# A change to a kernel

A Trainium2 kernel in raw Bass. Each change is traced through the code before it is run; then its result is given, and at the end why.

## The kernel

This version passes the check below. Parts that the changes do not touch are left out, as marked.

~~~python
# ... lines 1 to 3 stand in the diff
ALU = mybir.AluOpType
ACT = mybir.ActivationFunctionType
AX = mybir.AxisListType
F32 = mybir.dt.float32
F32R = mybir.dt.float32r
BF16 = mybir.dt.bfloat16
ds = bass.ds
P = 128
B, L, D = 2, 2048, 256
TOK = B * L
KD = D // P
TPB = 4
BT = TPB * P
NBLK = TOK // BT
NBB = NBLK // B
# ... lines 19 to 25 left out
HEADS, HD = 16, 16
GH = 4
NG = HEADS // GH
NGB = B * NG
# ... lines 30 to 40 left out
NE, FFN = 8, 512
# ... lines 42 to 45 left out
        self.eng, self.sem, self.start, self.n = eng, sem, 0, 0
# ... lines 47 to 57 left out
def front(nc, A, M):
    with ExitStack() as ctx:
        def sb(name, shape, dt=F32):
            return ctx.enter_context(nc.sbuf_tensor(name, shape, dt))
        def sem(name):
            return nc.alloc_semaphore(name)
        NXN = 3
        OWN = 3
        x_in = sb("f_x", [P, NBLK, TPB, D])
        xn = [sb(f"f_xn{s}", [P, TPB, D]) for s in range(NXN)]
# ... lines 68 to 71 left out
        rs = sb("f_rs", [P, NBLK, TPB])
# ... lines 73 to 78 left out
        aug_r = sb("f_augr", [P, NAUG], F32R)
# ... lines 80 to 82 left out
        part = [sb(f"f_part{i}", [P, BT]) for i in range(2)]
        tr = [[M["ps"][2 * i + k] for k in range(KD)] for i in range(2)]
        bu = [M["ps"][4 + i] for i in range(2)]
        ident, xnT, f2, pw, r1, r2 = M["ident"], M["xnT"], M["f2"], M["pw"], M["r1"], M["r2"]
        s_const, s_params = sem("front_consts_loaded"), sem("front_params_loaded")
        s_x = M["s_moved"]
# ... lines 89 to 98 stand in the diff
            with nc.allow_non_contiguous_dma(reason="a vector, one feature per partition"):
                eng.dma_start(dst, src).then_inc(done, 16)
        @block.sync
        def _(sp):
# ... lines 103 to 109 left out
            for dst, src in ((M["wa"][:, :, :], A["w_qkv"].rearrange("(k p) m -> p k m", p=P)),
# ... lines 111 to 113 left out
                sp.dma_start(dst, src).then_inc(M["s_mid_weights"], 16)
# ... lines 115 to 122 stand in the diff
            ch = Chain(pool, s_pool)
            pool.dma_start(ident[:, :], A["c_ident"]).then_inc(s_const, 16)
# ... lines 125 to 166 left out
        C = {n: cf[:, i:i + 1] for i, n in enumerate(
            ("e", "e1", "step", "G", "A", "sg", "S", "iS", "s2", "al", "z", "th", "c1", "c2"))}
        @block.scalar
        def _(act):
# ... lines 171 to 186 left out
            def take(n):
                b, at = n // NBB, n % NBB * BT
                for k in range(KD):
                    act.wait_ge(s_tr, n * KD + k + 1)
                    nc.scalar.activation(xnT[:, b, k, at:at + BT], tr[n % 2][k][:, :], ACT.Copy).then_inc(s_xnT, 1)
                act.wait_ge(s_bu, n + 1)
# ... lines 193 to 199 stand in the diff
# ... lines 200 to 231 left out
        def _(dve):
# ... lines 233 to 258 left out
            ch.did(v.tensor_scalar(C["A"], par[:, 2:3], 0.0, None, ALU.max))
# ... lines 260 to 265 left out
            ch.did(v.tensor_scalar(C["S"], C["sg"], 1.0, None, ALU.add))
# ... lines 267 to 273 left out
            ch.did(v.tensor_copy(pw[:, 0, 2:3], C["iS"]))
            ch.settle()
# ... lines 276 to 282 stand in the diff
            dve.sem_inc(s_step, 1)
# ... lines 284 to 339 left out
    for name, shape in (("c_mat", [P, D]), ("w_raw", [P, KD, D]), ("wa", [P, KD, 3 * D]), ("ba", [P, 4]),
                        ("bv", [P, D]), ("wb", [P, KD, 2 * D + 3 * KV * HD]), ("cos", [P, L]), ("sin", [P, L]),
                        ("cols", [P, KD, 4])):
        M[name] = ctx.enter_context(nc.sbuf_tensor("m_" + name, shape, F32))
# ... lines 344 to 347 left out
    at = HALF * j + n * HD
# ... lines 349 to 353 left out
        at = HALF * j + n * HD
# ... lines 355 to 357 left out
    at = HALF * j + DOTS
# ... lines 359 to 361 left out
    at, heads = HALF * j + DOTS, slice(j * PAIRS, (j + 1) * PAIRS)
# ... lines 363 to 365 left out
        def sb(name, shape, dt=F32):
            return ctx.enter_context(nc.sbuf_tensor(name, shape, dt))
        def sem(name):
            return nc.alloc_semaphore(name)
        ps, ident, xnT, y = M["ps"], M["ident"], M["xnT"], M["f2"]
        x_in = [sb(f"m_x{s}", [P, TPB, D]) for s in range(2)]
        x1 = [sb(f"m_x1{s}", [P, TPB, D]) for s in range(2)]
# ... lines 373 to 385 left out
        rs = sb("m_rs", [P, 2, TPB])
# ... lines 387 to 395 left out
        part = [sb(f"m_part{m}", [P, 2, BT], F32R) for m in range(NS)]
        s_w = M["s_mid_weights"]
        s_y, s_term = sem("mid_y_ready"), sem("mid_carried")
        s_x = [sem(f"mid_x_loaded{s}") for s in range(2)]
# ... lines 400 to 406 left out
        s_hi, s_xf, s_lo = sem("mid_high_part"), sem("mid_rope_ready"), sem("mid_low_part")
        s_va = sem("mid_v_ready")
        s_st = [sem(f"mid_rows_stored{s}") for s in range(2)]
        s_pst, s_vst = M["s_moved"][:NS], M["s_moved"][NS]
        s_ms, s_rsd = sem("mid_mean_square"), sem("mid_rms_ready")
        s_dve, s_act, s_zero = sem("mid_dve"), sem("mid_act"), sem("mid_zeroed")
        x_d = A["x"].rearrange("b (n p) d -> p (b n) d", p=P)
        x1_d = M["x1_d"].rearrange("(n p) d -> p n d", p=P)
        xn_d = M["xn_d"].rearrange("(n p) d -> p n d", p=P)
# ... lines 416 to 619 left out
                def high(m):
                    n = P if m < 6 else KV * HD
                    if m < 4:
                        act.wait_ge(s_pr, blk * 13 + (m + 1))
                    else:
                        act.wait_ge(s_xf, blk * 3 + (m - 3))
                    act.wait_ge(s_pst[m], blk * 16 + 16)
                    if m < 4:
                        sc.activation(part[m][:, 0, :], ps[BANK[m]][:, :], ACT.Identity,
                                      bias=ba[:, m:m + 1]).then_inc(s_hi, 1)
                    else:
                        sc.activation(part[m][0:n, 0, :], xf[(blk % 2 * NS + m) % 2][0:n, :], ACT.Copy).then_inc(s_hi, 1)
# ... lines 632 to 765 left out
STEPS = 2 * NGB
QB = 512
NQB = L // QB
# ... lines 769 to 771 left out
NPB = 16
# ... lines 773 to 805 left out
    last = [(what, k) for what, k in work if k < whole[what]]
    return first, work, last
def slot_table(work):
    at, held = {}, []
# ... lines 810 to 817 left out
def attention(nc, A, M):
    FILL = 2
    with ExitStack() as ctx:
        def sb(name, shape, dt=F32):
            return ctx.enter_context(nc.sbuf_tensor(name, shape, dt))
        def sem(name):
            return nc.alloc_semaphore(name)
        ps, ident = M["ps"], M["ident"]
# ... lines 826 to 837 left out
        zeros = sb("a_zeros", [P, FILL, DR])
        numbers = sb("a_numbers", [P, TOK // P])
# ... lines 840 to 844 left out
# ... lines 845 to 851 stand in the diff
        s_mr = [sem(f"att_max_rows_stored{i}") for i in range(NQB)]
        s_sc = sem("att_pair_scored")
# ... lines 854 to 858 left out
        s_os = [sem(f"att_rows_stored{i}") for i in range(2)]
        s_dve = sem("att_dve")
        BEFORE, WORK, LAST = orders()
# ... lines 862 to 868 stand in the diff
# ... lines 869 to 922 left out
        def _(sp):
# ... lines 924 to 946 left out
            def step(t):
                tb = t - NGB if t >= NGB else t
                b, g = tb // NG, tb % NG
                ao = M["ao_d"][t // NGB].rearrange("(k p) c -> p k c", p=P)
                for what, n in work_of(t):
                    if what == "rows":
                        rows(t, n)
                    elif what == "turn":
                        sp.wait_ge(s_te, t * NQB + (n + 1 + TE0))
# ... lines 956 to 974 stand in the diff
            def parts(t, n):
                high, low = (mpart[:, :, c, :].rearrange("p j (h k) -> p j h k", h=PAIRS) for c in range(2))
                top = row_top[:, :, :].rearrange("p (j h) k -> p j h k", j=2)
                pool.wait_ge(s_top, t * NQB + (n + 1 + TOP0))
# ... lines 979 to 985 stand in the diff
            for i in range(STEPS * FILLS, HSROWS // P // FILL):
                empty_rows(i)
            def step(t):
                for what, n in work_of(t):
                    if what == "rows":
                        parts(t, n)
                    elif what == "score" and (n - SLEAD) % LOAD_EVERY == 1 and (
                            n - SLEAD) // LOAD_EVERY < len(LOADS) and t + 2 < STEPS:
                        pool.wait_ge(s_pv, t * NGR + PV0)
                        pool.wait_ge(s_sc, t * NSP + n)
                        load(pool, t + 2, LOADS[(n - SLEAD) // LOAD_EVERY])
                    elif what == "score" and (n - SLEAD) % FILL_EVERY == 4:
                        empty_rows(t * FILLS + (n - SLEAD) // FILL_EVERY)
# ... lines 999 to 1158 left out
            def step(t):
                work = work_of(t)
                slot_of = slot_table(work)[0]
                for what, n in work:
                    if what == "score":
                        exponentials(t, n, slot_of[what, n])
                    elif what == "rows":
                        rows(t, n, slot_of[what, n] % RING)
                    elif what == "value":
                        qb, kt, _ = SCORES[n * PAIRS]
                        if kt == 4 * qb + 3:
                            act.wait_ge(s_tt, t * NQB + (qb - 2 + 1 + TT0))
                            act.wait_ge(s_pv, t * NGR + (n + 1 + PV0))
                            nc.scalar.activation(o_sb[qb % 2][:, :], ps_o[:, :], ACT.Copy).then_inc(s_oe, 1)
# ... lines 1173 to 1175 left out
        def _(dve):
# ... lines 1177 to 1200 left out
            def step(t):
                work = work_of(t)
                slot_of = slot_table(work)[0]
                for what, n in work:
                    if what == "max":
                        max_pair(t, n, [(slot_of[what, n] + j) % RING for j in range(2)])
                    elif what == "turn":
                        turned = ps[slot_of[what, n] % RING].rearrange("p (j h c) -> p j h c", j=4, h=GH)
                        dve.wait_ge(s_te, t * NQB + (n + TE0))
                        dve.wait_ge(s_tt, t * NQB + (n + 1 + TT0))
                        ch.did(v.reciprocal(rec[:, :, :], turned[:, :, :, HD]))
                        ch.settle()
                        dve.wait_ge(s_os[n % 2], t * (NQB // 2 * 16) + (n // 2 * 16 + 16))
                        v.tensor_tensor(o_row[n % 2][:, :, :].rearrange("p j (h c) -> p j h c", h=GH),
                                        turned[:, :, :, 0:HD],
                                        rec[:, :, :].unsqueeze(3).to_broadcast([P, 4, GH, HD]), ALU.mult
# ... lines 1217 to 1222 stand in the diff
DR = D + 2
HSROWS = NE * TOK + NE * TR
def after(nc, A, M, out):
    with ExitStack() as ctx:
        def sb(name, shape, dt=F32):
            return ctx.enter_context(nc.sbuf_tensor(name, shape, dt))
# ... lines 1229 to 1249 stand in the diff
        first = sb("p_first", [P, TPB])
# ... lines 1251 to 1255 left out
        odds = sb("p_odds", [P, NBLK, TPB])
        den = sb("p_den", [P, TPB])
# ... lines 1258 to 1263 left out
        ids = sb("p_ids", [P, TOK // P])
# ... lines 1265 to 1267 left out
        need, end, count = (sb(f"p_{n}", [P, NE]) for n in ("need", "end", "count"))
# ... lines 1269 to 1277 stand in the diff
        s_h, s_ht, s_hT = sem("post_h_ready"), sem("post_h_turned"), sem("post_hT_ready")
        s_lt, s_lc, s_lx, s_lg = (sem("post_logits_transposed"), sem("post_logits_copied"),
                                  sem("post_logits_turned"), sem("post_logits_ready"))
        s_hk = sem("post_h_kept")
# ... lines 1282 to 1288 stand in the diff
        out_v = out.rearrange("(n p) d -> p n d", p=P)
        w13_d = A["w13"].rearrange("e (k p) m -> p e k m", p=P)
# ... lines 1291 to 1293 left out
        def _(sp):
            def load(n):
                s = n % 2
                for tile, d in zip((ao[0][s], ao[1][s], x1[s], xn[s]), rows):
                    sp.dma_start(tile[:, :, :], d[:, n * TPB:(n + 1) * TPB, :]).then_inc(s_in[s], 16)
            def store(n):
                sp.dma_start(out_v[:, n * TPB:(n + 1) * TPB, :], res[n % 2][:, :, :]).then_inc(s_st[n % 2], 16)
            def expert(e):
                if e >= 2:
                    sp.wait_ge(M["s_high"], e - 1)
# ... lines 1304 to 1316 stand in the diff
                             (sums[:, 0, :], "c_sums")):
                sp.dma_start(dst, A[src]).then_inc(s_k, 16)
# ... lines 1319 to 1325 left out
            for n in range(NBLK - 2, NBLK):
                sp.wait_ge(s_xp, n + 1)
# ... lines 1328 to 1333 stand in the diff
            g.memset(ones[:, :], 1.0).then_inc(s_one, 1)
            g.memset(lgT[:, :], 0.0).then_inc(s_one, 1)
            def scatter(n):
                pool.wait_ge(s_place, n + 1)
                for c in range(2):
# ... lines 1339 to 1362 stand in the diff
                s = n % 2
# ... lines 1364 to 1369 stand in the diff
                            ins = pe.transpose(ps[2 * a + k][:, j * P:(j + 1) * P],
                                               ao[a][s][:, j, k * P:(k + 1) * P], ident[:, :])
# ... lines 1372 to 1382 left out
            def back(n):
# ... lines 1384 to 1390 stand in the diff
                    ins = pe.matmul(ps[2][0:NE, :], gate[:, k, :], h2T[:, k, :],
# ... lines 1392 to 1405 stand in the diff
                pe.matmul(to.rearrange("p (j e) -> p j e", e=NE), ones[:, :],
                          sums[:, n, :].unsqueeze(1).to_broadcast([P, TPB, NE]), start=False, stop=False)
# ... lines 1408 to 1414 left out
            for n in range(NBLK):
                if n + 1 < NBLK:
                    front(n + 1)
# ... lines 1418 to 1426 stand in the diff
        def _(act):
# ... lines 1428 to 1440 left out
            def back(n):
                for k in range(KD):
                    act.wait_ge(s_ht, n * KD + (k + 1))
                    sc.activation(h2T[:, k, :], ps[k][:, :], ACT.Copy).then_inc(s_hT, 1)
                act.wait_ge(s_lt, n + 1)
                sc.activation(lgT[0:NE, :], ps[2][0:NE, :], ACT.Copy).then_inc(s_lc, 1)
# ... lines 1447 to 1449 left out
            def high(e):
                own = M["w13"][:, e * KD:(e + 1) * KD, :]
                act.wait_ge(M["s_w13"][e % 2], e // 2 * 16 + 16)
                sc.activation(own, own.bitcast(F32), ACT.Copy).then_inc(M["s_high"], 1)
            act.wait_ge(s_one, 1)
            turned(0)
            norm(0)
# ... lines 1457 to 1471 stand in the diff
        def _(dve):
# ... lines 1473 to 1475 left out
            def step(ins):
                ch.did(ins)
                ch.settle()
            def residual(n):
                s = n % 2
# ... lines 1481 to 1486 stand in the diff
                    ch.did(v.tensor_tensor(res[s][:, two, :], ps[4 + q].rearrange("p (j d) -> p j d", j=2),
                                           x1[s][:, two, :], ALU.add))
# ... lines 1489 to 1497 left out
                v.tensor_tensor(res[s][:, :, :], res[s][:, :, :], xp[:, :, :], ALU.add).then_inc(s_xp, 1)
            def norm(n):
                dve.wait_ge(s_sq, n + 1)
# ... lines 1501 to 1510 stand in the diff
                dve.wait_ge(s_lx, n + 1)
                v.tensor_copy(lg[:, :, :], ps[3].rearrange("p (j e) -> p j e", j=TPB)[:, :, 0:NE]).then_inc(s_lg, 1)
                dve.wait_ge(s_lg, n + 1)
# ... lines 1514 to 1530 left out
            def places(n):
# ... lines 1532 to 1536 left out
                dve.wait_ge(s_take, n + 1)
                step(v.tensor_reduce(posf[:, :, :], picked[:, :, :, :], AX.X, ALU.add))
                step(v.tensor_copy(pos[:, n, :, :], posf[:, :, :]))
# ... lines 1540 to 1547 stand in the diff
                step(v.tensor_tensor(count[:, :], ps[0][:, 0:NE], start[:, :], ALU.subtract))
                step(v.tensor_tensor(more[:, :, :], count[:, :].unsqueeze(2).to_broadcast([P, NE, PER]),
# ... lines 1550 to 1564 left out
            norm(0)
# ... lines 1566 to 1574 stand in the diff
            logits(NBLK - 1)
# ... lines 1576 to 1581 stand in the diff
            return ctx.enter_context(nc.sbuf_tensor(name, shape, dt))
        def sem(name):
            return nc.alloc_semaphore(name)
        ps, ident, w13, w2, pos = M["ps"], M["ident"], M["w13"], M["w2"], M["pos"]
# ... lines 1586 to 1592 stand in the diff
        y = [sb(f"e_y{r}", [P, D]) for r in range(R)]
        token = [sb(f"e_token{r}", [P, 1], mybir.dt.uint32) for r in range(R)]
        weight = [sb(f"e_weight{r}", [P, 1]) for r in range(R)]
        last = [sb(f"e_last{c}", [P, DR]) for c in range(2)]
        sum0 = sb("e_sum0", [P, D])
        ps_g, ps_u = ps[0:2], ps[2:4]
        ps_t, ps_h, ps_y = ps[4:7]
# ... lines 1600 to 1608 stand in the diff
        s_st = [sem(f"exp_results_stored{r}") for r in range(R)]
        s_add, s_ok = sem("exp_results_added"), sem("exp_addition_landed")
# ... lines 1611 to 1617 stand in the diff
        def _(sp):
            for r in range(R):
                sp.sem_inc(s_st[r], 16)
# ... lines 1621 to 1623 left out
            def load(n, s):
                sp.wait_ge(s_ht, n + 1)
                sp.wait_ge(s_tag, n + 1)
                sp.dma_start(x_in[s][:, :], hs_d[:, ds(rows_of(n), 1), :].rearrange("p o d -> p (o d)")
                             ).then_inc(s_x[s], 16)
# ... lines 1629 to 1641 left out
            sp.wait_ge(s_add, NTILES * 16)
            sp.dma_start(out[0:P, :], sum0[:, :]).then_inc(s_first, 16)
            sp.wait_ge(s_first, STORED)
# ... lines 1645 to 1656 stand in the diff
                    pool.sem_inc(s_ok, 1)
# ... lines 1658 to 1669 stand in the diff
            pe.sem_inc(s_gt, AHEAD)
            pe.sem_inc(s_dn, AHEAD)
            pe.wait_ge(M["s_high"], NE)
# ... lines 1673 to 1682 left out
            def up(n, s):
                e = expert(n)
                pe.wait_ge(s_hT, n + (1 + AHEAD))
# ... lines 1686 to 1695 stand in the diff
# ... lines 1696 to 1733 left out
# ... lines 1734 to 1742 stand in the diff
                nc.scalar.activation(hT[0][s][:, :, :].rearrange("p k t -> p (k t)"), ps_h[:, 0:D],
                                     ACT.Copy).then_inc(s_hi, 1)
# ... lines 1745 to 1767 left out
        def _(dve):
# ... lines 1769 to 1787 left out
            def result(i, n, r):
                dve.wait_ge(s_dn, n + (1 + AHEAD))
# ... lines 1790 to 1799 stand in the diff
# ... lines 1800 to 1822 left out
def program(nc, A, out):
    with ExitStack() as ctx:
        def dram(name, shape, dt=F32):
            return nc.dram_tensor(name, shape, dt).ap()
        M = {"x1_d": dram("x1_rows", (TOK, D)), "xn_d": dram("xn_rows", (TOK, D)),
             "qa_d": dram("qa_parts", (2, B * D, L), F32), "ka_d": dram("ka_parts", (2, B * D, L), F32),
             "qb_d": dram("qb_parts", (2, B * D, L), F32), "kb_d": dram("kb_parts", (2, B * KV * HD, L), F32),
             "aug_d": dram("aug_rows", (2 * SLOPED + 2, HEADS, L), F32),
             "va_d": dram("va_tiles", (TOK, HEADS * VW)), "vb_d": dram("vb_tiles", (TOK, KV * VW)),
             "hs_d": dram("expert_rows", (HSROWS, DR)),
# ... lines 1833 to 1835 left out
        M["ident"] = ctx.enter_context(nc.sbuf_tensor("ident", [P, P], F32))
        with ExitStack() as early:
            def of_both(name, shape, dt):
                return early.enter_context(nc.sbuf_tensor(name, shape, dt))
# ... lines 1840 to 1845 left out
            with ExitStack() as first:
                def sb(name, shape, dt=F32):
                    return first.enter_context(nc.sbuf_tensor(name, shape, dt))
# ... lines 1849 to 1854 left out
                M["s_moved"] = [nc.alloc_semaphore(f"x_loaded_or_parts_stored{n}") for n in range(NBLK)]
# ... lines 1856 to 1861 stand in the diff
# ... lines 1862 to 1865 left out
        M["w13"] = keep("w13", [P, NE * KD, 2 * FFN], F32R)
# ... lines 1867 to 1872 stand in the diff
    import numpy as np
# ... lines 1874 to 1896 left out
    pos = np.arange(L, dtype=np.float32)[None, :]
# ... lines 1898 to 1901 left out
    at = np.arange(HEADS).reshape(NG, PAIRS, 2).transpose(0, 2, 1).reshape(-1)
# ... lines 1903 to 1927 left out
    feed, A = {}, {}
# ... lines 1929 to 1931 left out
        A[name] = nc.dram_tensor(f"in_{name}", a.shape, _mybir.dt.from_np(a.dtype), kind="ExternalInput").ap()
# ... lines 1933 to 1936 left out
~~~

## The check

Each version is built for the chip and then run in the instruction-level simulator with its race detector on. The run must end, and the outputs must be finite and agree with the reference within bounds. A version can fail by a data race, a semaphore race, a deadlock, NaN or inf, wrong values, a read of memory that it has not written, or a refusal by the build. The simulator fills memory that was never written with NaN and refuses most reads of bytes that still belong to an earlier tile. The race detector takes semaphore waits and drains, with what follows from them, as order. Queue order serves between TensorE's matmuls and transposes, except in the row-tile case below; on another engine it does not order a compute instruction's write after an earlier compute instruction's read, whatever the distance. It also counts as data races, when nothing orders them, two engines on one PSUM bank and 32-partition quadrant, reads included; two matmuls from different row tiles of one tiling mode into one bank and quadrant; and two Pool instructions in which different Q7 cores both read or both write the same 16 partitions, the cores being counted from each operand's start partition. A wait on an engine's compute instruction covers its earlier compute instructions. Most reads of SBUF or PSUM bytes last written under another tensor's name are refused, padding included.

## Change 1, to the kernel above

~~~diff
--- before.py
+++ after.py
@@ -1,3 +1,4 @@
+import math
 from contextlib import ExitStack
 import concourse.bass as bass
 from concourse import mybir
@@ -89,10 +90,10 @@
         s_var, s_sd, s_rs = sem("front_var_ready"), sem("front_sd_ready"), sem("front_inverse_ready")
         s_xn, s_xd, s_tr = sem("front_xn_ready"), sem("front_xn_first_ready"), sem("front_transposed")
         s_xnT, s_bu, s_f = sem("front_xnT_ready"), sem("front_bu_ready"), sem("front_bu_scaled")
-        s_dve, s_exp, s_arg, s_tanh, s_cf = (sem("front_dve"), sem("front_exp"), sem("front_tanh_arg"),
-                                             sem("front_tanh"), sem("front_coefs"))
+        s_dve, s_exp, s_arg, s_cf = (sem("front_dve"), sem("front_exp_then_tanh"), sem("front_tanh_arg"),
+                                     sem("front_coefs"))
         s_step, s_pool, s_pw = sem("front_matrix_ready"), sem("front_pool"), sem("front_powers_ready")
-        s_aug, s_augr, s_augst = sem("front_aug_loaded"), sem("front_aug_rounded"), sem("front_aug_stored")
+        s_aug, s_augr = sem("front_aug_loaded_then_stored"), sem("front_aug_rounded")
         x_d = A["x"].rearrange("b (n p) d -> p (b n) d", p=P)
         block = ctx.enter_context(nc.Block())
         def vector_load(eng, dst, src, done):
@@ -115,8 +116,8 @@
             sp.dma_start(aug[:, :], A["c_aug"]).then_inc(s_aug, 16)
             sp.wait_ge(s_augr, 1)
             sp.dma_start(M["aug_d"].rearrange("r h t -> (r h t)").rearrange("(p n) -> p n", p=P),
-                         aug_r[:, :].bitcast(F32)).then_inc(s_augst, 16)
-            sp.wait_ge(s_augst, 16)
+                         aug_r[:, :].bitcast(F32)).then_inc(s_aug, 16)
+            sp.wait_ge(s_aug, 32)
         @block.gpsimd
         def _(pool):
             g = nc.gpsimd
@@ -193,7 +194,7 @@
                 nc.scalar.activation(f2[:, n * BT:(n + 1) * BT], bu[n % 2][:, :], ACT.Copy,
                                      scale=C["c2"]).then_inc(s_f, 1)
             act.wait_ge(s_arg, 1)
-            nc.scalar.activation(C["th"], C["z"], ACT.Tanh, scale=1.0 / 1.99).then_inc(s_tanh, 1)
+            nc.scalar.activation(C["th"], C["z"], ACT.Tanh, scale=1.0 / 1.99).then_inc(s_exp, 1)
             deviation(0)
             deviation(1)
             act.wait_ge(s_cf, 1)
@@ -276,7 +277,7 @@
             dve.sem_inc(s_cf, 1)
             inverse(0)
             statistics(1)
-            dve.wait_ge(s_tanh, 1)
+            dve.wait_ge(s_exp, 2)
             ch.did(v.tensor_scalar(pw[:, 0, 3:4], C["th"], -1.99, 1.0, ALU.mult, ALU.add))
             ch.did(v.tensor_scalar(pw[:, 0, 1:2], C["th"], -1.99, None, ALU.mult))
             ch.settle()
@@ -845,7 +846,7 @@
         s_mt = sem("att_max_pair_scored")
         s_md = sem("att_max_tile_reduced")
         s_top = sem("att_row_maxima")
-        s_hi = sem("att_max_high_part")
+        s_hi = sem("att_zeroed_then_max_high_part")
         s_mp = sem("att_max_parts_ready")
         s_rt = sem("att_max_rows_turned")
         s_re = sem("att_max_rows_copied")
@@ -862,7 +863,7 @@
         HELD = slot_table(WORK)[1]
         HELD += [("pad", 0)] * (-len(HELD) % RING)
         NSC = 2 * NSP
-        EX0, PV0, OE0, TT0, TE0, RT0, RE0, MP0, TOP0, MD0 = 16, NPB // GH, 1, 2, NQB, 1, NQB, 1, NQB, 512
+        EX0, PV0, OE0, TT0, TE0, RT0, RE0, MP0, TOP0, MD0, HI0 = 16, NPB // GH, 1, 2, NQB, 1, NQB, 1, NQB, 512, 2
         NL = 2 * (2 * NPROD + 2) * 16
         NMR = 2 * 16
         FILLS = 8
@@ -956,19 +957,22 @@
                         sp.dma_start(ao[:, ds(b * KT + n * 4, 4), ds(g * (GH * HD), GH * HD)],
                                      o_row[n % 2][:, :, :]).then_inc(s_os[n % 2], 16)
             for t in range(STEPS):
+                if t == STEPS - 1:
+                    for o in range(2):
+                        sp.wait_ge(s_os[o], (STEPS - 2) * NQB // 2 * 16 + 16)
+                    first_rows(sp, A, M)
                 step(t)
             for o in range(2):
                 sp.wait_ge(s_os[o], STEPS * NQB // 2 * 16 + 16)
         @block.gpsimd
         def _(pool):
-            s_z = sem("att_zeroed")
             pool.sem_inc(s_mp, MP0)
-            nc.gpsimd.memset(zeros[:, :, :], 0.0).then_inc(s_z, 1)
+            nc.gpsimd.memset(zeros[:, :, :], 0.0).then_inc(s_hi, 1)
             pool.dma_start(numbers[:, :], A["c_ids"]).then_inc(s_zs, 16)
-            pool.wait_ge(s_z, 1)
+            pool.wait_ge(s_hi, 1)
             pool.wait_ge(s_zs, 16)
-            nc.gpsimd.tensor_copy(zeros[:, :, D], numbers[:, 0:1].to_broadcast([P, FILL])).then_inc(s_z, 1)
-            pool.wait_ge(s_z, 2)
+            nc.gpsimd.tensor_copy(zeros[:, :, D], numbers[:, 0:1].to_broadcast([P, FILL])).then_inc(s_hi, 1)
+            pool.wait_ge(s_hi, HI0)
             hs = M["hs_d"].rearrange("(n p) d -> p n d", p=P)
             def empty_rows(i):
                 pool.dma_start(hs[:, i * FILL:(i + 1) * FILL, :], zeros[:, :, :]).then_inc(s_zs, 16)
@@ -979,7 +983,7 @@
                 pool.wait_ge(s_rt, t * NQB + (n + RT0))
                 nothing = zeros[:, 0, 0:4 * GH].rearrange("p (j h k) -> p j h k", j=2, h=PAIRS)
                 nc.gpsimd.tensor_tensor(high, top, nothing, ALU.add).then_inc(s_hi, 1)
-                pool.wait_ge(s_hi, t * NQB + (n + 1))
+                pool.wait_ge(s_hi, t * NQB + (n + 1 + HI0))
                 nc.gpsimd.tensor_tensor(low, top, high.bitcast(F32), ALU.subtract).then_inc(s_mp, 1)
             for n in range(AHEAD):
                 parts(0, n)
@@ -1217,6 +1221,36 @@
                                         ).then_inc(s_te, 1)
             for t in range(STEPS):
                 step(t)
+SBUF_END = 229344
+F32_BYTES = 4
+def at_top(nc, M):
+    at = SBUF_END
+    def place(name, shape, dt=F32):
+        nonlocal at
+        at -= math.prod(shape[1:]) * F32_BYTES
+        return nc.alloc_sbuf_tensor_at(name, shape, dt, offset=at)
+    M["rows0"] = [place(f"t_rows{i}", [P, TPB, D]) for i in range(4)]
+    M["w_post"] = [place(f"t_w{i}", [P, KD, D]) for i in range(2)]
+    M["bo"], M["ln2"], M["gate"] = place("t_bo", [P, D]), place("t_ln2", [P, D]), place("t_gate", [P, KD, NE])
+    M["top"] = at
+    at = SBUF_END
+    M["low"] = place("t_w13low", [P, NE * KD, 2 * FFN], F32R)
+def first_rows(eng, A, M):
+    for tile, d in zip(M["rows0"], (M["ao_d"][0], M["ao_d"][1], M["x1_d"], M["xn_d"])):
+        eng.dma_start(tile[:, :, :], d.rearrange("(n p) d -> p n d", p=P)[:, 0:TPB, :]).then_inc(M["s_in"][0], 16)
+    for dst, src in ((M["w_post"][0][:, :, :], A["w_out"].rearrange("(k p) m -> p k m", p=P)),
+                     (M["w_post"][1][:, :, :], A["wo"].rearrange("(k p) m -> p k m", p=P)),
+                     (M["gate"][:, :, :], A["gate"].rearrange("(k p) m -> p k m", p=P)),
+                     (M["ln2"][:, :], A["ln2"].partition_broadcast(P)),
+                     (M["bo"][:, :], A["b_out"].partition_broadcast(P))):
+        eng.dma_start(dst, src).then_inc(M["s_w_post"], 16)
+def low_slot(e):
+    return (NE - 1) * KD - e * KD
+def low_of(eng, A, M, e):
+    at = low_slot(e)
+    eng.dma_start(M["low"][:, at:at + KD, :].bitcast(F32),
+                  A["w13"].rearrange("e (k p) m -> p e k m", p=P)[:, e, :, :]).then_inc(M["s_moved"][e], 16)
+OWN_LOW = 2
 TR = P
 NTILES = TOK * 2 // TR + NE
 PER = TOK // TR
@@ -1229,21 +1263,18 @@
         def sem(name):
             return nc.alloc_semaphore(name)
         ps, ident, pos = M["ps"], M["ident"], M["pos"]
-        ao = [[sb(f"p_ao{a}{s}", [P, TPB, D]) for s in range(2)] for a in range(2)]
-        x1 = [sb(f"p_x1{s}", [P, TPB, D]) for s in range(2)]
-        xn = [sb(f"p_xn{s}", [P, TPB, D]) for s in range(2)]
+        ao = [[M["rows0"][a], sb(f"p_ao{a}", [P, TPB, D])] for a in range(2)]
+        x1 = [M["rows0"][2], sb("p_x1", [P, TPB, D])]
+        xn = [M["rows0"][3], sb("p_xn", [P, TPB, D])]
         aoT = [sb(f"p_aoT{a}", [P, KD, BT]) for a in range(2)]
-        w = [sb(f"p_w{a}", [P, KD, D]) for a in range(2)]
-        bo = sb("p_bo", [P, D])
+        w, bo, ln2, gate = M["w_post"], M["bo"], M["ln2"], M["gate"]
         xp = sb("p_xp", [P, TPB, D])
         res = [sb(f"p_res{s}", [P, TPB, D]) for s in range(2)]
         sq = sb("p_sq", [P, TPB, D], BF16)
-        h2 = sb("p_h2", [P, TPB, D])
         h2T = sb("p_h2T", [P, KD, BT])
-        row = [[sb(f"p_row{c}{s}", [P, TPB, DR]) for s in range(2)] for c in range(2)]
+        NROW = 3
+        row = [[sb(f"p_row{c}{s}", [P, TPB, DR]) for s in range(NROW)] for c in range(2)]
         ms, msv, sd, rs = (sb(f"p_{n}", [P, TPB]) for n in ("ms", "msv", "sd", "rs"))
-        ln2 = sb("p_ln2", [P, D])
-        gate = sb("p_gate", [P, KD, NE])
         lgT = sb("p_lgT", [P, BT])
         lg, ranked, masked = (sb(f"p_{n}", [P, TPB, NE]) for n in ("lg", "ranked", "masked"))
         top = [sb(f"p_top{c}", [P, TPB]) for c in range(2)]
@@ -1269,9 +1300,9 @@
         past, skip = (sb(f"p_{n}", [P, NTILES, NE]) for n in ("past", "skip"))
         et, sk, tr = (sb(f"p_{n}", [P, NTILES]) for n in ("et", "sk", "tr"))
         tiny = sb("p_tiny", [P, 1])
-        s_w, s_one = sem("post_weights_loaded"), sem("post_ones_and_zeros")
+        s_w, s_one = M["s_w_post"], sem("post_ones_and_zeros")
         s_k = sem("post_consts_loaded")
-        s_in = [sem(f"post_rows_loaded{s}") for s in range(2)]
+        s_in = M["s_in"]
         s_at, s_aoT = sem("post_attention_turned"), sem("post_aoT_ready")
         s_pj, s_xp = sem("post_projected"), sem("post_residual_ready")
         s_sq, s_ms, s_sd = sem("post_squares_summed"), sem("post_mean_square"), sem("post_rms_ready")
@@ -1282,7 +1313,8 @@
         s_st = [sem(f"post_residual_stored{s}") for s in range(2)]
         s_gap, s_odds = sem("post_logit_gap"), sem("post_odds")
         s_sel, s_pre, s_take = sem("post_experts_chosen"), sem("post_places_counted"), sem("post_places_read")
-        s_place, s_sc, s_cnt = sem("post_places_ready"), sem("post_rows_scattered"), sem("post_totals_ready")
+        s_place, s_cnt = sem("post_places_ready"), sem("post_totals_ready")
+        s_sc = [sem(f"post_rows_scattered{s}") for s in range(NROW)]
         s_dve = sem("post_dve")
         rows = [M["ao_d"][0], M["ao_d"][1], M["x1_d"], M["xn_d"]]
         rows = [d.rearrange("(n p) d -> p n d", p=P) for d in rows]
@@ -1304,13 +1336,6 @@
                 sp.dma_start(M["w13"][:, e * KD:(e + 1) * KD, :].bitcast(F32), w13_d[:, e, :, :]
                              ).then_inc(M["s_w13"][e % 2], 16)
                 sp.dma_start(M["w2"][:, e * FT:(e + 1) * FT, :], w2_d[:, e, :, :]).then_inc(M["s_w2"], 16)
-            load(0)
-            for dst, src in ((w[0][:, :, :], A["w_out"].rearrange("(k p) m -> p k m", p=P)),
-                             (w[1][:, :, :], A["wo"].rearrange("(k p) m -> p k m", p=P)),
-                             (gate[:, :, :], A["gate"].rearrange("(k p) m -> p k m", p=P)),
-                             (ln2[:, :], A["ln2"].partition_broadcast(P)),
-                             (bo[:, :], A["b_out"].partition_broadcast(P))):
-                sp.dma_start(dst, src).then_inc(s_w, 16)
             load(1)
             for dst, src in ((rank[:, :], "c_rank"), (upper[:, :], "c_upper"), (start[:, :], "c_start"),
                              (ids[:, :], "c_ids"), (steps[:, :, :], "c_steps"), (tiles[:, :], "c_tiles"),
@@ -1328,6 +1353,8 @@
                 store(n)
             for s in range(2):
                 sp.wait_ge(s_st[s], NBLK // 2 * 16)
+        def scattered(n):
+            return (n // NROW + 1) * 2 * TPB * 16
         @block.gpsimd
         def _(pool):
             g = nc.gpsimd
@@ -1339,24 +1366,26 @@
                     for j in range(TPB):
                         pool.indirect_dma_start(
                             out=M["hs_d"], out_offset=bass.IndirectOffsetOnAxis(ap=pos[:, n, c, j:j + 1], axis=0),
-                            in_=row[c][n % 2][:, j, :], in_offset=None).then_inc(s_sc, 16)
+                            in_=row[c][n % NROW][:, j, :], in_offset=None).then_inc(s_sc[n % NROW], 16)
             for n in range(NBLK):
                 if n >= 2:
                     scatter(n - 2)
-                    pool.wait_ge(s_sc, (n - 1) * 2 * TPB * 16)
+                if n >= NROW:
+                    pool.wait_ge(s_sc[n % NROW], scattered(n - NROW))
                 if n == 0:
                     pool.wait_ge(s_k, 7 * 16)
                     pool.wait_ge(s_xp, 1)
                     g.tensor_copy(M["res0"][:, :], res[0][:, 0, :]).then_inc(s_hk, 1)
+                for c in range(2):
+                    g.tensor_copy(row[c][n % NROW][:, :, D], ids[:, n * TPB:(n + 1) * TPB]).then_inc(s_hk, 1)
                 pool.wait_ge(s_h, n + 1)
-                for c in range(2):
-                    g.tensor_copy(row[c][n % 2][:, :, D], ids[:, n * TPB:(n + 1) * TPB]).then_inc(s_hk, 1)
-                    g.tensor_copy(row[c][n % 2][:, :, 0:D], h2[:, :, :]).then_inc(s_hk, 1)
+                g.tensor_copy(row[1][n % NROW][:, :, 0:D], row[0][n % NROW][:, :, 0:D]).then_inc(s_hk, 1)
             for n in range(NBLK - 2, NBLK):
                 scatter(n)
-            pool.wait_ge(s_sc, NBLK * 2 * TPB * 16)
+            for n in range(NBLK - NROW, NBLK):
+                pool.wait_ge(s_sc[n % NROW], scattered(n))
         def kept(n):
-            return 1 + 4 * (n + 1)
+            return 1 + 3 * (n + 1)
         @block.tensor
         def _(pe):
             def front(n):
@@ -1364,6 +1393,8 @@
                 pe.wait_ge(s_in[s], (n // 2 + 1) * 64)
                 if n >= 2:
                     pe.wait_ge(s_lg, n - 1)
+                if n >= 3:
+                    pe.wait_ge(s_take, n - 2)
                 for a in range(2):
                     for k in range(KD):
                         for j in range(TPB):
@@ -1384,7 +1415,7 @@
                 pe.wait_ge(s_h, n + 1)
                 for k in range(KD):
                     for j in range(TPB):
-                        ins = pe.transpose(ps[k][:, j * P:(j + 1) * P], h2[:, j, k * P:(k + 1) * P], ident[:, :])
+                        ins = pe.transpose(ps[k][:, j * P:(j + 1) * P], row[0][n % NROW][:, j, k * P:(k + 1) * P], ident[:, :])
                     ins.then_inc(s_ht, 1)
                 pe.wait_ge(s_hT, n * KD + KD)
                 for k in range(KD):
@@ -1392,14 +1423,15 @@
                                     start=(k == 0), stop=(k == KD - 1))
                 ins.then_inc(s_lt, 1)
                 pe.wait_ge(s_lc, n + 1)
-                if n >= 1:
-                    pe.wait_ge(s_take, n)
+                taken = n if n == NBLK - 1 else n - 1
+                if taken >= 1:
+                    pe.wait_ge(s_take, taken)
                 for j in range(TPB):
                     ins = pe.transpose(ps[3][:, j * P:(j + 1) * P], lgT[:, j * P:(j + 1) * P], ident[:, :])
                 ins.then_inc(s_lx, 1)
             def places(n):
                 pe.wait_ge(s_sel, n + 1)
-                pe.wait_ge(s_lg, min(n + 2, NBLK) if n >= NBLK - 1 else n + 1)
+                pe.wait_ge(s_lg, n + 2 if n < NBLK - 2 else n + 1)
                 to = ps[3][:, 0:TPB * NE]
                 chosen = sel[:, n, :, :].rearrange("p j e -> p (j e)")
                 pe.matmul(to, upper[:, :], chosen, start=True, stop=False)
@@ -1418,9 +1450,11 @@
                 if n == 1:
                     pe.wait_ge(s_k, 7 * 16)
                     pe.wait_ge(s_one, 2)
+                if n < NBLK - 1:
+                    back(n)
                 if n >= 1:
                     places(n - 1)
-                back(n)
+            back(NBLK - 1)
             places(NBLK - 1)
             pe.matmul(ps[0][:, 0:NE], ones[:, :], sums[:, NBLK, :], start=True, stop=True).then_inc(s_cnt, 1)
         @block.scalar
@@ -1457,15 +1491,19 @@
             for n in range(NBLK):
                 if n + 1 < NBLK:
                     turned(n + 1)
-                if n >= 1:
-                    high(n - 1)
+                if n < NBLK - 1:
+                    back(n)
                 if n >= 1:
                     odds_of(n - 1)
                     if n + 1 < NBLK:
                         sc.activation(tiny[:, :], ones[:, 0:1], ACT.Sqrt)
-                back(n)
+                    high(n - 1)
                 if n + 1 < NBLK:
                     norm(n + 1)
+                if n == NBLK - 2:
+                    for e in range(OWN_LOW):
+                        low_of(act, A, M, e)
+            back(NBLK - 1)
             odds_of(NBLK - 1)
             high(NE - 1)
         @block.vector
@@ -1481,6 +1519,8 @@
                 dve.wait_ge(s_in[s], (n // 2 + 1) * 64)
                 if n >= 2:
                     dve.wait_ge(s_st[s], n // 2 * 16)
+                if n == 2:
+                    dve.wait_ge(s_hk, 1)
                 dve.wait_ge(s_pj, n * 2 + 1)
                 for q in range(2):
                     two = slice(2 * q, 2 * q + 2)
@@ -1501,10 +1541,10 @@
                 v.tensor_scalar(msv[:, :], ms[:, :], 1.0 / D, LN_EPS, ALU.mult, ALU.add).then_inc(s_ms, 1)
                 dve.wait_ge(s_sd, n + 1)
                 step(v.reciprocal(rs[:, :], sd[:, :]))
-                if n >= 1:
-                    dve.wait_ge(s_hk, kept(n - 1))
+                if n >= NROW:
+                    dve.wait_ge(s_sc[n % NROW], scattered(n - NROW))
                 for j in range(TPB):
-                    ins = v.scalar_tensor_tensor(h2[:, j, :], xp[:, j, :], rs[:, j:j + 1], ln2[:, :],
+                    ins = v.scalar_tensor_tensor(row[0][n % NROW][:, j, 0:D], xp[:, j, :], rs[:, j:j + 1], ln2[:, :],
                                                  ALU.mult, ALU.mult)
                 ins.then_inc(s_h, 1)
             def logits(n):
@@ -1540,8 +1580,8 @@
                 dve.wait_ge(s_odds, n + 1)
                 dve.wait_ge(s_hk, kept(n))
                 step(v.tensor_scalar(den[:, :], odds[:, n, :], 1.0, None, ALU.add))
-                step(v.reciprocal(row[0][n % 2][:, :, D + 1], den[:, :]))
-                v.tensor_tensor(row[1][n % 2][:, :, D + 1], odds[:, n, :], row[0][n % 2][:, :, D + 1],
+                step(v.reciprocal(row[0][n % NROW][:, :, D + 1], den[:, :]))
+                v.tensor_tensor(row[1][n % NROW][:, :, D + 1], odds[:, n, :], row[0][n % NROW][:, :, D + 1],
                                 ALU.mult).then_inc(s_place, 1)
             def table():
                 dve.wait_ge(s_cnt, 1)
@@ -1566,9 +1606,9 @@
             dve.wait_ge(s_k, 7 * 16)
             for n in range(NBLK - 1):
                 residual(n + 1)
+                logits(n)
                 if n >= 1:
                     places(n - 1)
-                logits(n)
                 norm(n + 1)
                 select(n)
             places(NBLK - 2)
@@ -1576,6 +1616,12 @@
             select(NBLK - 1)
             places(NBLK - 1)
             table()
+            for i in range(OWN_LOW * KD):
+                dve.wait_ge(M["s_moved"][i // KD], M["raw"][i // KD])
+                dve.wait_ge(M["s_high"], i // KD + 1)
+                part = M["low"][:, low_slot(i // KD) + i % KD, :]
+                v.tensor_tensor(part, part.bitcast(F32), M["w13"][:, i, :].bitcast(F32),
+                                ALU.subtract).then_inc(M["s_low"], 1)
 def experts(nc, A, M, out):
     with ExitStack() as ctx:
         def sb(name, shape, dt=F32):
@@ -1586,7 +1632,7 @@
         R = 4
         x_in = [sb(f"e_x{s}", [P, DR]) for s in range(2)]
         hT = [[sb(f"e_hT{c}{s}", [P, KD, P], F32R) for s in range(2)] for c in range(2)]
-        low = sb("e_w13low", [P, NE * KD, 2 * FFN], F32R)
+        low = M["low"]
         si = [sb(f"e_silu{s}", [P, FFN]) for s in range(2)]
         g = [sb(f"e_g{s}", [P, FFN]) for s in range(2)]
         gT = [sb(f"e_gT{s}", [P, FT, P]) for s in range(2)]
@@ -1600,9 +1646,7 @@
         s_x = [sem(f"exp_rows_loaded{s}") for s in range(2)]
         s_tag = sem("exp_tokens_kept")
         s_ht, s_hi, s_hT = sem("exp_rows_turned"), sem("exp_hT_high_ready"), sem("exp_hT_ready")
-        s_raw, s_low = M["s_moved"], sem("exp_w13_low_ready")
-        RAW = [M["moved"][e] + 16 for e in range(NE)]
-        w13_d = A["w13"].rearrange("e (k p) m -> p e k m", p=P)
+        s_raw, s_low = M["s_moved"], M["s_low"]
         s_up, s_si, s_g = sem("exp_up_ready"), sem("exp_silu_ready"), sem("exp_product_ready")
         s_gt, s_gT = sem("exp_product_turned"), sem("exp_gT_ready")
         s_dn, s_y = sem("exp_down_ready"), sem("exp_result_weighted")
@@ -1611,7 +1655,6 @@
         s_last, s_first = sem("exp_first_rows_gathered"), sem("exp_first_rows_summed_then_stored")
         SUMMED, STORED = 2, 18
         AHEAD = 2
-        OWN_LOW = 2
         hs_d = M["hs_d"].rearrange("(n p) d -> p n d", p=P)
         block = ctx.enter_context(nc.Block())
         @block.sync
@@ -1645,12 +1688,19 @@
         @block.gpsimd
         def _(pool):
             pool.sem_inc(s_ok, R)
-            pool.wait_ge(s_low, OWN_LOW * KD)
             for i in range(OWN_LOW * KD, NE * KD):
-                pool.wait_ge(s_raw[i // KD], RAW[i // KD])
-                nc.gpsimd.tensor_tensor(low[:, i, :], low[:, i, :].bitcast(F32), w13[:, i, :].bitcast(F32),
+                pool.wait_ge(s_raw[i // KD], M["raw"][i // KD])
+                part = low[:, low_slot(i // KD) + i % KD, :]
+                nc.gpsimd.tensor_tensor(part, part.bitcast(F32), w13[:, i, :].bitcast(F32),
                                         ALU.subtract).then_inc(s_low, 1)
             for n in range(NTILES):
+                if n == NTILES - 1:
+                    for r in range(R):
+                        pool.wait_ge(s_st[r], NTILES // R * 16 + 16)
+                    for c in range(2):
+                        pool.indirect_dma_start(
+                            out=last[c][:, :], out_offset=None, in_=M["hs_d"],
+                            in_offset=bass.IndirectOffsetOnAxis(ap=pos[:, 0, c, 0:1], axis=0)).then_inc(s_last, 16)
                 pool.wait_ge(s_y, n + 1 + AHEAD)
                 if n >= 1:
                     pool.wait_ge(s_add, n * 16)
@@ -1658,12 +1708,6 @@
                 pool.indirect_dma_start(
                     out=out, out_offset=bass.IndirectOffsetOnAxis(ap=token[n % R][:, :], axis=0),
                     in_=y[n % R][:, :], in_offset=None, compute_op=ALU.add).then_inc(s_add, 16)
-            for r in range(R):
-                pool.wait_ge(s_st[r], NTILES // R * 16 + 16)
-            for c in range(2):
-                pool.indirect_dma_start(
-                    out=last[c][:, :], out_offset=None, in_=M["hs_d"],
-                    in_offset=bass.IndirectOffsetOnAxis(ap=pos[:, 0, c, 0:1], axis=0)).then_inc(s_last, 16)
         @block.tensor
         def _(pe):
             pe.sem_inc(s_ht, AHEAD)
@@ -1686,10 +1730,10 @@
                 pe.wait_ge(s_g, n + 1)
                 pe.wait_ge(s_low, e * KD + KD)
                 for k in range(KD):
-                    for c, of in ((0, w13), (0, low), (1, w13)):
+                    for c, of, at in ((0, w13, e * KD + k), (0, low, low_slot(e) + k), (1, w13, e * KD + k)):
                         for part, bank in enumerate((ps_g[s], ps_u[s])):
                             ins = pe.matmul(bank[:, :], hT[c][s][:, k, :],
-                                            of[:, ds(e * KD + k, 1), part * FFN:(part + 1) * FFN].rearrange(
+                                            of[:, ds(at, 1), part * FFN:(part + 1) * FFN].rearrange(
                                                 "p o m -> p (o m)"), start=(k == 0 and c == 0 and of is w13),
                                             stop=(k == KD - 1 and c == 1))
                 ins.then_inc(s_up, 1)
@@ -1734,9 +1778,11 @@
             down(n + 1, 1)
         @block.scalar
         def _(act):
-            for e in range(NE):
-                act.dma_start(low[:, e * KD:(e + 1) * KD, :].bitcast(F32), w13_d[:, e, :, :]).then_inc(s_raw[e], 16)
             act.sem_inc(s_gT, AHEAD)
+            for s in range(2):
+                act.wait_ge(s_x[s], 16)
+            for e in range(OWN_LOW, NE):
+                low_of(act, A, M, e)
             def rows(n, s):
                 act.wait_ge(s_ht, n + (1 + AHEAD))
                 act.wait_ge(s_up, n + 1)
@@ -1790,10 +1836,6 @@
                 dve.wait_ge(s_st[r], i * 16 + 16)
                 dve.wait_ge(s_ok, n + 1)
                 v.tensor_scalar(y[r][:, :], ps_y[:, 0:D], weight[r][:, :], None, ALU.mult).then_inc(s_y, 1)
-            for i in range(OWN_LOW * KD):
-                dve.wait_ge(s_raw[i // KD], RAW[i // KD])
-                v.tensor_tensor(low[:, i, :], low[:, i, :].bitcast(F32), w13[:, i, :].bitcast(F32),
-                                ALU.subtract).then_inc(s_low, 1)
             low_rows(0, 0)
             for n in range(2):
                 tags(0, n, n, n)
@@ -1856,6 +1898,9 @@
                 front(nc, A, M)
                 middle(nc, A, M)
                 M["moved"] = [16 + NBLK * 16] * (NBLK - 1) + [16 + NBLK * 32]
+            at_top(nc, M)
+            M["s_in"] = [nc.alloc_semaphore(f"post_rows_loaded{i}") for i in range(2)]
+            M["s_w_post"] = nc.alloc_semaphore("post_weights_loaded")
             attention(nc, A, M)
         def keep(name, shape, dt=F32):
             return ctx.enter_context(nc.sbuf_tensor(name, shape, dt))
@@ -1867,6 +1912,8 @@
         M["w2"] = keep("w2", [P, NE * FT, D])
         M["s_w13"] = [nc.alloc_semaphore(f"w13_loaded{i}") for i in range(2)]
         M["s_high"], M["s_w2"] = nc.alloc_semaphore("w13_high_ready"), nc.alloc_semaphore("w2_loaded")
+        M["s_low"] = nc.alloc_semaphore("w13_low_ready")
+        M["raw"] = [M["moved"][e] + 16 for e in range(NE)]
         after(nc, A, M, out)
         experts(nc, A, M, out)
 def constants():
~~~

### Trace

**Step 1. Hunks, in order.**
- Front: `s_tanh` folds into `s_exp` (wait 2), `s_augst` into `s_aug` (wait 32).
- Attention: `s_z` folds into `s_hi`, with `HI0 = 2`. SP runs `first_rows` before its last step.
- `at_top`: tiles at fixed addresses, `rows0`, `w_post`, `bo`, `ln2`, `gate`, with `low` over the same bytes.
- After, buffers: `h2` removed, `row` on `NROW = 3`, `s_sc` one per slot, `kept` 1+3(n+1).
- After, order: PE and DVE put `back`/`logits` before `places`, and ACT puts `back` before `odds_of`; PE waits on `s_take` and `s_lg` change (`ps[3]`). ACT loads `low` for experts 0 and 1, and DVE subtracts.
- Experts: `low` indexed by `low_slot`; ACT loads experts 2..7 after `s_x`; the Pool gather moves into tile 71.

**Step 2. Merged semaphores.**
Tanh waits on `s_arg`, set by DVE from the exponential. If the exponential adds 1, as its old name and the new wait imply, 2 means tanh. The exponential's line is left out.
`s_aug`: the load gives 16, the store follows `s_augr`, and 32 needs both.
`s_hi`: memset 1, copy 2. `parts(t,n)` then waits t·4+n+3 after adding one, which counts exactly.

**Step 3. `first_rows` during attention.**
`NGB` = 8 and `STEPS` = 16. Before step 15 SP waits 14·32+16 = 464, so the stores of steps 0..13 have landed. Can a step-14 store fill that count early? DVE waits on `s_os[n % 2]` for the prior store before rewriting `o_row`, so the stores of one slot never overlap.
The read rows are tokens 0..511, batch 0. `ao_d[0]` is finished at step 7 and batch 0 of `ao_d[1]` at step 11, so steps 14 and 15 touch batch 1 only.
Five weight loads give 80 on `s_w_post`, and four rows give 64 on `s_in[0]`: the same counts as the removed lines.

**Step 4. Addresses.**
`rows0[0..3]` start at 225248, 221152, 217056 and 212960. The weights reach down to 206752. `low` covers 163808..229344.
`low_slot(0)` = 14 gives 221152..229344, over `rows0[0]` and `[1]`. `low_slot(1)` = 12 gives 212960..221152, over `rows0[2]` and `[3]`. Weights lie below 212960 and are untouched during `after`.
Printed permanent tiles come to about 100 KB. The printed large tiles of `after` add about 70 KB, with smaller ones below 206752 plausible; `experts` adds about 26 KB, well under 163808. Attention's own total is left out.

**Step 5. Are `rows0` readers finished when ACT loads `low`?**
The last user of slot 0 is block 6. ACT issues after `norm(7)`, which must square `xp` of block 7; its own wait is left out, but `s_xp` is the semaphore for that data. `residual(7)` follows `residual(6)` on DVE, and `residual(6)` waited on `s_pj`, behind PE's transposes. That closes it, given that wait.
DVE then waits `s_moved` to `raw` and `s_high` to e+1. The bytes were written under `t_w13low`, so the name agrees.

**Step 6. Three row slots.**
`scattered(n-3)` = (n//3)·128: n=3 gives 128, n=7 gives 256. Eight DMAs of 16 make 128. The final waits, n=5,6,7, are 256, 384 and 384, matching 2, 3 and 3 uses.
`norm(n)` on DVE overwrites `row[0]`: the scatter is waited on, the Pool copy was covered by `kept(n-3)` in `places(n-3)`, and PE's transposes by `s_lx` in `logits(n-3)`. Pool waits `s_sc` before rewriting the tags. Pool increments per block are 2+1 = 3, plus one for `res0`, so `kept` is exact.
`residual(2)` would overwrite `res[0]` while Pool copies it; `dve.wait_ge(s_hk, 1)` holds it.

**Step 7. PSUM after reordering.**
PE runs f0, f1, b0, f2, b1, p0, f3, b2, p1 … f7, b6, p5, p6, b7, p7.
f3 writes `ps[3]` after p0: `s_take >= 1`. It also follows b1: `s_lg >= 2`. f7: `s_take >= 5` for p4, `s_lg >= 6` for b5.
b6 follows p4 and waits 5. b7 follows p6 and waits 7. p0 follows b1: `s_lg >= 2`. p5: 7. p6 follows b6: 7. p7: 8. Each names the preceding use.
Banks 0 to 2 are released by `s_hT` and `s_lc` within `back`.

**Step 8. `lgT` on ACT.**
`back(n)` now precedes `odds_of(n-1)`, so the old chain through `s_gap` is gone. Does anything keep ACT from rewriting `lgT` under the transposes of b(n-1)? `act.wait_ge(s_lt, n + 1)` waits for a PE matmul issued after them, and the Trainium skill's tensor page says matmuls complete in program order. Held.

**Step 9. Deadlock.**
DVE runs r2, L1, P0, N2, S1, r3, L2, P1. P0 needs p0, after b1, and `odds_of(0)`, which ACT reaches after `back(1)` and S0. N2 needs `norm(2)` on ACT, after `odds_of(0)` and `high(0)`. f3 needs L1 and P0, both earlier on DVE.
N3 waits for scatter 0, issued in Pool's block 2 after P0. Pool's block 1 needed only N1. At the tail P6 needs p6 and `odds_of(6)`, both before b7 and L7. No cycle appears. SP's loop lines are left out.

**Step 10. Does `logits(n)` spoil what `places(n-1)` reads?**
`sel`, `odds` and `pos` are indexed by n. The remaining operands of `places` are left out; the printed names show no conflict. `select(n)` stays behind `places(n-1)`.

**Step 11. Experts.**
Pool's removed `s_low` wait separated DVE's increments from its own; DVE's four now finish in the preceding block. PE's waits e·2+2 still count.
At tile 71 Pool waits `s_st[r]` at 304, eighteen stores plus the initial 16. `result(71)` needs `s_ok` 72; after tile 70 it stands at 4+70 = 74. Thus the last store does not depend on Pool's last add.
ACT's wait on `s_x` needs only the first row loads, which need no `low`. `low_slot(e)` with a run-time `e` is 14−2e, within 0..14; whether the builder takes the reversed subtraction is not settled by printed lines.

**Step 12. Forecast.**
No fault follows from the printed lines. The riskiest access is the `low` DMA over `rows0` while `after` still runs; the order `residual(6)`, `residual(7)`, then `norm(7)` closes it. Remaining doubt lies in the fixed-address allocation and attention's unseen size. A pass is expected.

Verdict before the run: it passes the check (chance of passing: 75 in 100).

### Result

The version passed the check. It also gave the right result on a Trainium2 chip.

## Why change 1 passed

A near version failed with a data race:

~~~text
RaceCondition: Single-core race (core 0)
WRITE(p_res0) without proper synchronization with prior op READ(p_res0) which is Pool instruction #655, but this WRITE is only synchronized with Pool instructions through #654.
Prior Instruction I-31360 :  PL TensorCopy wait:S[post_residual_ready]>=1 out=[dt.float32@res0_set:[[256, 128], [1, 256]]] in=[dt.float32@p_res0_set:[[1024, 128], [1, 256]]]  update:S[post_h_kept]++1
Current Instruction I-32391 : DVE TensorTensor wait:S[post_projected]>=5 out=[dt.float32@p_res0_set:[[1024, 128], [1, 512]]] in=[dt.float32@banks_set+2048:[[4096, 128], [1, 512]], dt.float32@t_rows2_2801_set:[[1024, 128], [1, 512]]] op=AluOpType.add  update:S[post_dve]++1
~~~

From that version to this one (the hunks that bear on the fault; 13 others are left out):

~~~diff
--- before.py
+++ after.py
@@ -1517,4 +1520,6 @@
                 if n >= 2:
                     dve.wait_ge(s_st[s], n // 2 * 16)
+                if n == 2:
+                    dve.wait_ge(s_hk, 1)
                 dve.wait_ge(s_pj, n * 2 + 1)
                 for q in range(2):
~~~

The easiest place to break is block 0's copy `g.tensor_copy(M["res0"][:, :], res[0][:, 0, :])` on Pool. Two blocks later `residual(2)` on DVE writes `res[0]` again, since s = 2 % 2 = 0.

In the starting kernel `norm(1)` held `dve.wait_ge(s_hk, kept(n - 1))`, with kept(0) = 5. DVE passed it before `residual(2)`, so the copy was covered. The change drops that wait with `h2`. The new wait in `norm` begins at n = 3 and is on `s_sc`. The next `s_hk` wait, `kept(0)` in `places(0)`, comes after `residual(2)`, as it did before the change.

The near version lacked any replacement, and its message names the pair: the Pool copy I-31360, Pool instruction #655, reads `p_res0`, and DVE I-32391 writes it, synchronized only through #654. The wait `S[post_projected]>=5` is n·2+1 with n = 2. The wait in `residual` for `s_st` covers the output store, not Pool's read.

This version adds `if n == 2: dve.wait_ge(s_hk, 1)`. The res0 copy is the first instruction to raise `s_hk`, so the count 1 means it. The rule comes from the stated check and the message: a write after another engine's read needs a wait that covers that read. The Trainium skill's overview likewise says engines run in parallel and synchronize only through semaphores.

The trace in hindsight. The forecast was right. Step 6 decided it: it named the overwrite of `res[0]` by `residual(2)` during Pool's copy and closed it with `dve.wait_ge(s_hk, 1)`. It did not say that the removed `kept(n - 1)` wait in `norm` had done this work before. Step 7 is false on two points: by its own order b6 directly follows f7, not p4, and p6 directly follows p5, not b6, so `s_take` at 5 and `s_lg` at 7 do not name the preceding use of `ps[3]`; for b6 the read of f7 is ordered by the `s_aoT` wait in `front`. For p6 the read of p5 is ordered by `pe.wait_ge(s_sel, n + 1)`, taking `s_sel` to be raised by `select`, as its name says: `select(6)` follows `places(5)` on DVE, which holds `dve.wait_ge(s_take, n + 1)`. 

Steps 2, 4, 5, 9, 10 and 11 leaned partly on left-out lines. The pass settles, for the simulator, the doubts about fixed addresses, attention's space and the reversed run-time `low_slot(e)`; the chip run also gave the right result.

To carry over. When a buffer is removed together with the wait that guarded it, list every other access which that wait also ordered on the same engine, and find the line that now orders each one.
